# Rescheduling record placement, the record load, two normalisation passes and the pool engine's first scatter in the pipelined GNN and MoE loop

A Trainium2 kernel in raw Bass, reviewed for correctness before it was run.

## The reference

~~~python
import numpy as np
import jax
import jax.numpy as jnp
def _softmax(x, axis=-1):
    return jax.nn.softmax(x, axis=axis)
def _gelu(x):
    return jax.nn.gelu(x, approximate=True)
def _silu(x):
    return jax.nn.silu(x)
def _sigmoid(x):
    return jax.nn.sigmoid(x)
def _layernorm(x, axis=-1, eps=1e-05):
    m = jnp.mean(x, axis=axis, keepdims=True)
    v = jnp.var(x, axis=axis, keepdims=True)
    return (x - m) / jnp.sqrt(v + eps)
def _scatter_add(tgt, idx, src, axis=0):
    return tgt.at[idx].add(src)
def _segment_sum(src, seg, n):
    return jax.ops.segment_sum(src, seg, n)
kernel_name = 'mk_adj_ffn_d1_adj_r2_ae4b2f'
def setup_inputs(seed: int=0):
    np.random.seed(seed)
    _w = jnp.asarray
    def _rec_inputs():
        import jax
        import jax.numpy as jnp
        _gk = jax.random.key(seed)
        x = -0.0005207 + 1.001 * jax.random.normal(jax.random.fold_in(_gk, 1), (8, 1024, 128), jnp.float32)
        _a = jax.random.bernoulli(jax.random.fold_in(_gk, 2), 0.00390625, (1024, 1024))
        _a = jnp.logical_or(_a, jnp.swapaxes(_a, -1, -2))
        _a = jnp.logical_or(_a, jnp.eye(1024, dtype=bool))
        adj = _a.astype(jnp.int32)
        return (x, adj)
    x, adj = _rec_inputs()
    def _L0_gnn_setup():
        import jax, jax.numpy as jnp
        import numpy as np
        import math
        CHUNK = 128
        NUM_HEADS = 4
        EPS = 1e-05
        key = jax.random.key(seed)
        ks = jax.random.split(key, 12)
        B, N, F = (4, 1024, 128)
        x = jax.random.normal(ks[0], (B, N, F), dtype=jnp.float32)
        adj_matrix = jax.random.randint(ks[1], (N, N), 0, 2, dtype=jnp.int32)
        s = 1.0 / math.sqrt(F)
        Wq = jax.random.normal(ks[2], (F, F), dtype=jnp.float32) * s
        bq = jnp.zeros((F,), dtype=jnp.float32)
        Wk = jax.random.normal(ks[3], (F, F), dtype=jnp.float32) * s
        bk = jnp.zeros((F,), dtype=jnp.float32)
        Wv = jax.random.normal(ks[4], (F, F), dtype=jnp.float32) * s
        bv = jnp.zeros((F,), dtype=jnp.float32)
        Wo = jax.random.normal(ks[5], (F, F), dtype=jnp.float32) * s
        bo = jnp.zeros((F,), dtype=jnp.float32)
        gamma = jnp.ones((F,), dtype=jnp.float32)
        beta = jnp.zeros((F,), dtype=jnp.float32)
        return {'x': x, 'adj_matrix': adj_matrix, 'Wq': Wq, 'bq': bq, 'Wk': Wk, 'bk': bk, 'Wv': Wv, 'bv': bv, 'Wo': Wo, 'bo': bo, 'gamma': gamma, 'beta': beta}
    _L0_gnn_all = _L0_gnn_setup()
    _L0_gnn_in = {k: v for k, v in _L0_gnn_all.items() if k in ('Wq', 'bq', 'Wk', 'bk', 'Wv', 'bv', 'Wo', 'bo', 'gamma', 'beta')}
    del _L0_gnn_all
    def _L0_ffn_setup():
        import jax, jax.numpy as jnp
        import numpy as np
        D_MODEL = 128
        EXPERT_DIM = 256
        NUM_EXPERTS = 8
        TOP_K = 2
        SEQ_LEN = 1024
        BATCH = 2
        key = jax.random.key(seed)
        ks = jax.random.split(key, 8)
        s = 0.02
        x = jax.random.normal(ks[0], (SEQ_LEN, BATCH, D_MODEL), dtype=jnp.float32)
        Wg = jax.random.normal(ks[1], (D_MODEL, NUM_EXPERTS), dtype=jnp.float32) * s
        bg = jax.random.normal(ks[2], (NUM_EXPERTS,), dtype=jnp.float32) * s
        bias = jnp.zeros((NUM_EXPERTS,), dtype=jnp.float32)
        W1 = jax.random.normal(ks[3], (NUM_EXPERTS, D_MODEL, EXPERT_DIM), dtype=jnp.float32) * s
        b1 = jax.random.normal(ks[4], (NUM_EXPERTS, EXPERT_DIM), dtype=jnp.float32) * s
        W2 = jax.random.normal(ks[5], (NUM_EXPERTS, EXPERT_DIM, D_MODEL), dtype=jnp.float32) * s
        b2 = jax.random.normal(ks[6], (NUM_EXPERTS, D_MODEL), dtype=jnp.float32) * s
        return {'x': x, 'Wg': Wg, 'bg': bg, 'bias': bias, 'W1': W1, 'b1': b1, 'W2': W2, 'b2': b2}
    _L0_ffn_all = _L0_ffn_setup()
    _L0_ffn_in = {k: v for k, v in _L0_ffn_all.items() if k in ('Wg', 'bg', 'bias', 'W1', 'b1', 'W2', 'b2')}
    del _L0_ffn_all
    return {'x': x, 'adj': adj, 'L0_gnn_Wq': _L0_gnn_in['Wq'], 'L0_gnn_bq': _L0_gnn_in['bq'], 'L0_gnn_Wk': _L0_gnn_in['Wk'], 'L0_gnn_bk': _L0_gnn_in['bk'], 'L0_gnn_Wv': _L0_gnn_in['Wv'], 'L0_gnn_bv': _L0_gnn_in['bv'], 'L0_gnn_Wo': _L0_gnn_in['Wo'], 'L0_gnn_bo': _L0_gnn_in['bo'], 'L0_gnn_gamma': _L0_gnn_in['gamma'], 'L0_gnn_beta': _L0_gnn_in['beta'], 'L0_ffn_Wg': _L0_ffn_in['Wg'], 'L0_ffn_bg': _L0_ffn_in['bg'], 'L0_ffn_bias': _L0_ffn_in['bias'], 'L0_ffn_W1': _L0_ffn_in['W1'], 'L0_ffn_b1': _L0_ffn_in['b1'], 'L0_ffn_W2': _L0_ffn_in['W2'], 'L0_ffn_b2': _L0_ffn_in['b2']}
def reference(x, adj, L0_gnn_Wq, L0_gnn_bq, L0_gnn_Wk, L0_gnn_bk, L0_gnn_Wv, L0_gnn_bv, L0_gnn_Wo, L0_gnn_bo, L0_gnn_gamma, L0_gnn_beta, L0_ffn_Wg, L0_ffn_bg, L0_ffn_bias, L0_ffn_W1, L0_ffn_b1, L0_ffn_W2, L0_ffn_b2):
    import jax
    import jax.numpy as jnp
    def _L0_gnn_ref(x, adj_matrix, Wq, bq, Wk, bk, Wv, bv, Wo, bo, gamma, beta):
        import jax, jax.numpy as jnp
        import numpy as np
        import math
        CHUNK = 128
        NUM_HEADS = 4
        EPS = 1e-05
        B, N, Fin = x.shape
        H = NUM_HEADS
        Dout = Wq.shape[0]
        Dh = Dout // H
        Nc = N // CHUNK
        q = (x @ Wq.T + bq).reshape(B, N, H, Dh).transpose(0, 2, 1, 3)
        k = (x @ Wk.T + bk).reshape(B, N, H, Dh).transpose(0, 2, 1, 3)
        v = (x @ Wv.T + bv).reshape(B, N, H, Dh).transpose(0, 2, 1, 3)
        kc = k.reshape(B, H, Nc, CHUNK, Dh)
        vc = v.reshape(B, H, Nc, CHUNK, Dh)
        scores = jnp.einsum('bhnd,bhjcd->bhnjc', q, kc) / jnp.sqrt(jnp.asarray(Dh, dtype=q.dtype))
        scores = jnp.clip(scores, -10.0, 10.0)
        mask = adj_matrix.reshape(N, Nc, CHUNK)[None, None]
        scores = jnp.where(mask == 0, jnp.asarray(-10.0, scores.dtype), scores)
        attn = jax.nn.softmax(scores, axis=-1)
        ctx = jnp.einsum('bhnjc,bhjcd->bhnd', attn, vc)
        ctx = ctx.transpose(0, 2, 1, 3).reshape(B, N, Dout)
        out = ctx @ Wo.T + bo
        out = out + x
        mu = jnp.mean(out, axis=-1, keepdims=True)
        var = jnp.mean(jnp.square(out - mu), axis=-1, keepdims=True)
        out = (out - mu) * jax.lax.rsqrt(var + EPS) * gamma + beta
        return out
    def _L0_ffn_ref(x, Wg, bg, bias, W1, b1, W2, b2):
        import jax, jax.numpy as jnp
        import numpy as np
        D_MODEL = 128
        EXPERT_DIM = 256
        NUM_EXPERTS = 8
        TOP_K = 2
        SEQ_LEN = 1024
        BATCH = 2
        x_flat = x.reshape(-1, D_MODEL)
        gate_logits = x_flat @ Wg + bg + bias
        topk_vals, topk_idx = jax.lax.top_k(gate_logits, TOP_K)
        topk_w = jax.nn.softmax(topk_vals, axis=-1)
        combine = (jax.nn.one_hot(topk_idx, NUM_EXPERTS, dtype=x.dtype) * topk_w[..., None]).sum(axis=1)
        h = jax.nn.relu(jnp.einsum('td,edh->teh', x_flat, W1) + b1)
        y = jnp.einsum('teh,ehd->ted', h, W2) + b2
        out = jnp.einsum('ted,te->td', y, combine)
        return out.reshape(x.shape)
    x = x + _L0_gnn_ref(_layernorm(x, axis=-1), adj, L0_gnn_Wq, L0_gnn_bq, L0_gnn_Wk, L0_gnn_bk, L0_gnn_Wv, L0_gnn_bv, L0_gnn_Wo, L0_gnn_bo, L0_gnn_gamma, L0_gnn_beta)
    x = x + _L0_ffn_ref(_layernorm(x, axis=-1), L0_ffn_Wg, L0_ffn_bg, L0_ffn_bias, L0_ffn_W1, L0_ffn_b1, L0_ffn_W2, L0_ffn_b2)
    return x
_drawn_inputs = setup_inputs
def setup_inputs(seed=0):
    import zlib
    import numpy as np
    out = dict(_drawn_inputs(seed))
    spreads = {'L0_gnn_bq': (0.0, 0.566),
     'L0_gnn_bk': (0.0, 2.0),
     'L0_gnn_bv': (0.0, 0.1),
     'L0_gnn_bo': (0.0, 0.331),
     'L0_gnn_gamma': (1.0, 0.2),
     'L0_gnn_beta': (0.0, 0.1),
     'L0_ffn_bias': (0.0, 0.454)}
    factors = {'L0_ffn_Wg': 2.89,
     'L0_ffn_bg': 8.0,
     'L0_ffn_W1': 3.163,
     'L0_ffn_b1': 29.758,
     'L0_ffn_b2': 6.473}
    for name, (base, spread) in spreads.items():
        noise = np.random.default_rng([zlib.crc32(name.encode()), seed]).standard_normal(out[name].shape)
        drawn = base * np.exp(spread * noise) if base else spread * noise
        out[name] = jnp.asarray(drawn.astype(out[name].dtype))
    for name, factor in factors.items():
        out[name] = (out[name] * factor).astype(out[name].dtype)
    return out
~~~

## The kernel before

This version passed the check below.

Parts that the change does not touch are left out, as marked.

~~~python
from contextlib import ExitStack
import numpy as np
import concourse.bass as bass
from concourse import mybir
F32 = mybir.dt.float32
F32R = mybir.dt.float32r
BF16 = mybir.dt.bfloat16
I32 = mybir.dt.int32
ALU = mybir.AluOpType
ACT = mybir.ActivationFunctionType
AX_X = mybir.AxisListType.X
P = 128
HEADS = 4
DH = P // HEADS
GROUPS = 32
LAG = 3
EPS = 1e-5
E_HI = float(np.exp(np.float32(10.0)))
E_LO = float(np.exp(np.float32(-10.0)))
FAR = 1.0e30
NO_EDGE = -float(2.0 ** 60)
ADDED = (0, 2, 4, 6)
BOUNDED = (1, 3, 5, 7)
STEPS = 19
TILE = 512
RANKS = 10
# ... lines 27 to 30 left out
def gnn_moe_kernel(nc, x, adjT, WqT, WkT, WvT, WoT, bq, bk, bv, bo, gamma, beta,
                   Wg, bg, bias, W1, b1, W2, b2, out):
    B, N, F = x.shape[0], adjT.shape[0], WqT.shape[0]
    KT = N // P
    HALF = N // 2
    E = Wg.shape[1]
    HID = W1.shape[2]
    NH = HID // P
    T = B * N
    REC = F + 2 * E
    REGION = T + TILE
    TILES = 2 * T // TILE + E
    AREAS = 2 * E
    SCALE = float(1.0 / np.sqrt(np.float32(DH)))
    ctx = ExitStack()
    with ctx:
        def sb(name, shape, dt=F32):
            return ctx.enter_context(nc.sbuf_tensor(name, shape, dt))
        def ps(name, shape, dt=F32):
            return ctx.enter_context(nc.psum_tensor(name, shape, dt))
        def sem(name):
            return ctx.enter_context(nc.semaphore(name))
        xn_dram = nc.dram_tensor("xn_scratch", [B, P, KT * F], F32, kind="Internal").ap()
        x1_dram = nc.dram_tensor("x1_scratch", [B, P, KT * F], F32, kind="Internal").ap()
        x3_dram = nc.dram_tensor("x3_scratch", [B, P, KT * F], F32, kind="Internal").ap()
        rec_dram = nc.dram_tensor("rec_scratch", [E * REGION + E * TILE, REC], F32, kind="Internal").ap()
        y_dram = nc.dram_tensor("y_scratch", [2 * T + AREAS * TILE, F], F32, kind="Internal").ap()
        pick_dram = nc.dram_tensor("pick_scratch", [TILES, E], F32, kind="Internal").ap()
        q_dram, k_dram = (nc.dram_tensor(f"{n}_scratch", [4, DH, HEADS, N], F32, kind="Internal").ap() for n in "qk")
        den_dram = nc.dram_tensor("den_scratch", [HEADS, KT, HALF], F32, kind="Internal").ap()
        rden_dram = nc.dram_tensor("rden_scratch", [HEADS, KT, HALF], F32, kind="Internal").ap()
# ... lines 62 to 225 left out
        FILLS = 12 + KT
        TABLE = 10 + E
# ... lines 228 to 239 left out
        def _(sp):
# ... lines 241 to 244 left out
            def store_parts(j, half, n):
                sp.wait_ge(pre_dve, 6 * j + 3 + 2 * n + half)
                cols = slice(half * HALF, (half + 1) * HALF)
                for row, src in enumerate(((q_hi, q_lo, q_hi, q_lo), (k_hi, k_hi, k_lo, k_lo))[n]):
                    sp.dma_start((q_dram, k_dram)[n][row, :, :, cols].rearrange("d h n -> h d n"),
                                 src[:, cols if n == 0 else slice(None)].bitcast(F32)).then_inc((q_stored, k_stored)[n][half], 16)
            def stack_q(j, half):
                sp.wait_ge(q_stored[half], 64 * j + 64)
# ... lines 253 to 288 left out
            hand_v(0, 0)
            def body(i, att, pre, first, second, third, fourth):
                if att:
                    hand_v(i, 1)
# ... lines 293 to 307 left out
                if second:
                    sp.wait_ge(x1_done, 2 * (i - 2) + 2)
                    sp.dma_start(x1_dram[bass.ds(i - 2, 1)].rearrange("a p n -> p (a n)"),
                                 x1[:].rearrange("p t f -> p (t f)")).then_inc(x1_stored, 16)
                if first:
                    sp.dma_start(xpost[:].rearrange("p t f -> p (t f)"),
# ... lines 314 to 318 left out
                if second:
                    sp.wait_ge(x3_done, KT * (i - 2) + KT)
                    sp.dma_start(x3_dram[bass.ds(i - 2, 1)].rearrange("a p n -> p (a n)"),
                                 x3[:].rearrange("p t f -> p (t f)")).then_inc(x3_stored, 16)
                if pre:
                    store_parts(i + 1, 1, 1)
# ... lines 325 to 339 left out
            def load_tile(k, u):
# ... lines 341 to 347 left out
                sp.dma_start(b1_t[u], b1[bass.ds(e, 1)].rearrange("a p n -> p (a n)")).then_inc(tile_in[u], 16)
                sp.dma_start(b2_t[u], b2[bass.ds(e, 1)].to_broadcast([P, F])).then_inc(tile_in[u], 16)
                sp.dma_start(pick2_t[u].rearrange("p (c e) -> p c e", e=E),
                             pick_dram[bass.ds(t, 1)].unsqueeze(1).to_broadcast([P, 2, E])).then_inc(tile_in[u], 16)
                sp.dma_start(rec_t[u], rec_dram[bass.ds(row, TILE)].rearrange("(a p) r -> p a r", p=P)).then_inc(tile_in[u], 16)
            for u in range(4):
# ... lines 354 to 371 left out
        def _(pe):
# ... lines 373 to 434 left out
            def turn_x3(j, half):
                pe.wait_ge(x3_done, KT * j + 4 * half + 4)
                for t in range(4):
                    mm = pe.transpose(side_ps[:, t * P:(t + 1) * P], x3[:, 4 * half + t, :], ident[:])
# ... lines 439 to 445 left out
            def ranks(j):
# ... lines 447 to 449 left out
                pe.matmul(side_ps[:, KT * E:2 * KT * E], ones[:], before[:, 0:KT, :].rearrange("p t e -> p (t e)"),
                          start=False, stop=True).then_inc(rank_mm, 1)
            pe.wait_ge(fills, FILLS)
            pe.wait_ge(wproj_in, 16 * 5)
# ... lines 454 to 456 left out
            pe.wait_ge(fill_dve, KT + len(BOUNDED) + 1)
            def body(i, att, pre, first, second, third, fourth):
                for g in range(GROUPS):
                    if att:
# ... lines 461 to 465 left out
                    if g == 1 and (third or fourth):
                        if third:
                            pe.wait_ge(x3T_done, 2 * (i - 3) + 2)
                            logits(i - 3)
                        if fourth:
                            ranks(i - 4)
                    if g == 3 and second:
                        if third:
                            pe.wait_ge(top_dve, STEPS * (i - 3) + 1)
                        else:
                            pe.wait_ge(pre_dve, 6 * i + 6)
                        project(i - 2, 1)
                    if pre and g in (6, 8, 10, 12, 14, 17):
                        u = (6, 8, 10, 12, 14, 17).index(g)
                        if u > 0:
                            before_prepare(i + 1, u)
                        elif second:
                            pe.wait_ge(o_done, 2 * (i - 2) + 2)
                        else:
                            before_prepare(i + 1, 0)
                        prepare(i + 1, u)
                    if g == 20 and first:
                        if isinstance(i, int) and i == 1:
                            pe.wait_ge(consts_in, 16 * 8)
                        if pre:
# ... lines 491 to 493 left out
                        project(i - 1, 0)
                    if g == 23 and pre:
                        if first:
                            pe.wait_ge(o_done, 2 * (i - 1) + 1)
                        else:
                            before_prepare(i + 1, 6)
                        prepare(i + 1, 6)
                    if g == 26 and second:
                        if pre:
                            pe.wait_ge(pre_dve, 6 * (i + 1) + 5)
                        elif first:
                            pe.wait_ge(o_done, 2 * (i - 1) + 1)
                        else:
                            pe.wait_ge(o_done, 2 * (i - 2) + 2)
                        turn_x3(i - 2, 0)
                    if g == 28 and pre:
                        if second:
                            pe.wait_ge(x3T_done, 2 * (i - 2) + 1)
                        else:
                            before_prepare(i + 1, 7)
                        prepare(i + 1, 7)
                    if g == 31 and second:
                        if pre:
                            pe.wait_ge(pre_dve, 6 * (i + 1) + 6)
                        else:
                            pe.wait_ge(x3T_done, 2 * (i - 2) + 1)
                        turn_x3(i - 2, 1)
            iterations(pe, body)
            pe.wait_ge(slot_dve, 6 * B)
            pe.matmul(side_ps[:, 0:E], ones[:], before[:, KT, :], start=True, stop=True).then_inc(rank_mm, 1)
            def turn_records(k, u):
                pe.wait_ge(tile_in[u], 96 * k + 96)
                at_least(pe, xT_done, 4 * k + u)
                for a in range(4):
                    mm = pe.transpose(side_ps[:, a * P:(a + 1) * P], rec_t[u][:, a, 0:F], ident[:])
                mm.then_inc(xT_mm, 1)
            def hidden_units(k, u):
                t, s = 4 * k + u, u % 2
                pe.wait_ge(xT_done, t + 1)
                at_least(pe, hid_done, NH * (t - 1))
                for h in range(NH):
                    mm = pe.matmul(score_ps[:, s, h, :], w1_t[u][:, h * P:(h + 1) * P], xT_t[s], start=True, stop=True)
                mm.then_inc(hid_mm, 1)
            def tile_output(k, u):
                t, s = 4 * k + u, u % 2
                pe.wait_ge(hid_done, NH * (t + 1))
                at_least(pe, y_dve, 4 * (t - 1))
                for a in range(4):
                    for h in range(NH):
                        mm = pe.matmul(ctx_ps[:, s, a * F:(a + 1) * F], hidden[:, s, h, a * P:(a + 1) * P],
# ... lines 544 to 564 left out
        def _(act):
            def exponentials(i, g):
                G = GROUPS * i + g
# ... lines 568 to 577 left out
            def copy_sums(i, half):
                U = 2 * i + half
# ... lines 580 to 582 left out
            def store_sums(i, half):
                U = 2 * i + half
# ... lines 585 to 589 left out
            def load_sums(i, half):
                U = 2 * i + half
# ... lines 592 to 594 left out
            def store_reciprocals(i, half):
                U = 2 * i + half
# ... lines 597 to 599 left out
            def spread_reciprocals(i, half):
                U = 2 * i + half
# ... lines 602 to 605 left out
                act.dma_start(rdenB[:].rearrange("p j n -> p (j n)"),
                              rden_dram.rearrange("h j n -> h (j n)").unsqueeze(1).to_broadcast([HEADS, DH, KT * HALF])
                              ).then_inc(rdenB_in, 16)
            def normalise(n, j, src, dst, done, tiles):
                for t in tiles:
                    act.activation(dst[:, t, :], src[:, t, :], ACT.Identity, bias=shift[n][:, t:t + 1],
# ... lines 612 to 617 left out
            def evacuate(j, u):
                act.wait_ge(pre_mm, 8 * j + u + 1)
                if u < 2:
                    act.activation(xnT[:, u * 512:(u + 1) * 512], side_ps[:], ACT.Copy).then_inc(pre_act, 1)
                else:
                    half, n = u % 2, u // 2 - 2
                    at_least(act, (q_in, k_in)[n][half], 16 * j)
                    if n == 1:
                        at_least(act, k_stored[1 - half], 64 * (j + half))
                    act.activation((q_hi[:, half * HALF:(half + 1) * HALF], k_hi[:])[n], side_ps[:], ACT.Identity,
                                   bias=(bq_c, bk_c)[n][:, 0:1]).then_inc(pre_act, 1)
            def copy_turned(j, half):
                act.wait_ge(g_mm, 3 * j + half + 1)
                act.activation(x3T[:, half * 512:(half + 1) * 512], side_ps[:], ACT.Copy).then_inc(x3T_done, 1)
            act.dma_start(wo[:], WoT).then_inc(consts_in, 16)
            act.dma_start(wg_sb[:], Wg).then_inc(consts_in, 16)
            for t, src in ((bv_b, bv), (bo_b, bo), (gamma_b, gamma), (beta_b, beta), (bg_b, bg), (bias_b, bias)):
                act.dma_start(t[:], src.rearrange("(a f) -> a f", a=1).to_broadcast([P, src.shape[0]])
                              ).then_inc(consts_in, 16)
            act.wait_ge(wproj_in, 16 * 5)
# ... lines 638 to 641 left out
            def body(i, att, pre, first, second, third, fourth):
                for g in range(GROUPS):
                    if att:
                        exponentials(i, g)
                        if g % 2 and 5 <= g <= 19:
                            copy_context(i, 0, (g - 5) // 2)
                        if g % 2 and g >= 21:
                            copy_context(i, 1, (g - 21) // 2)
                        if g == 18:
# ... lines 651 to 657 left out
                        if g == 28:
                            spread_reciprocals(i, 0)
                    if first:
                        if g in (1, 3):
                            copy_context(i - 1, 1, 6 + g // 2)
                        if g == 2:
                            copy_sums(i - 1, 1)
                        if g == 3:
                            store_sums(i - 1, 1)
                        if g == 5:
                            load_sums(i - 1, 1)
                        if g == 9:
                            store_reciprocals(i - 1, 1)
                        if g == 12:
                            spread_reciprocals(i - 1, 1)
                    if pre:
                        if g in (2, 3, 4, 5):
                            first_norm(i + 1, (2 * g - 4, 2 * g - 3))
                        if g in (6, 8, 14, 17, 23, 28):
                            evacuate(i + 1, {6: 0, 8: 1, 14: 4, 17: 5, 23: 6, 28: 7}[g])
                    if second:
                        if 8 <= g <= 11:
                            act.wait_ge(norm_ready[1], 4 * (i - 2) + 4)
                            normalise(1, i - 2, attn, attn, ln2_done, range(2 * (g - 8), 2 * (g - 7)))
                        if 22 <= g <= 25:
                            act.wait_ge(norm_ready[2], 4 * (i - 2) + 4)
                            at_least(act, g_mm, 3 * (i - 2))
                            at_least(act, x3_stored, 16 * (i - 2))
                            normalise(2, i - 2, x1, x3, x3_done, range(2 * (g - 22), 2 * (g - 21)))
                        if g == 26:
                            at_least(act, g_mm, 3 * (i - 2))
                            copy_turned(i - 2, 0)
                        if g == 31:
                            copy_turned(i - 2, 1)
                    if fourth and g == 1:
                        at_least(act, rec_stored, 32 * KT * (i - 4))
                        act.wait_ge(x3_stored, 16 * (i - 4) + 16)
                        act.dma_start(rec[:, :, 0:F], x3_dram[bass.ds(i - 4, 1)].rearrange("a p (t f) -> p (a t) f", f=F)
                                      ).then_inc(rec_in, 16)
                    if third and g == 17:
                        act.wait_ge(top_dve, STEPS * (i - 3) + 12)
                        act.activation(ed[:], dm[:], ACT.Exp).then_inc(ed_done, 1)
            iterations(act, body)
            def copy_turned_records(k, u):
                t = 4 * k + u
                act.wait_ge(xT_mm, t + 1)
                at_least(act, hid_mm, t - 1)
                act.activation(xT_t[u % 2], side_ps[:], ACT.Copy).then_inc(xT_done, 1)
            def relus(k, u):
                t, s = 4 * k + u, u % 2
                act.wait_ge(hid_mm, t + 1)
                at_least(act, y_mm, t - 1)
                for h in range(NH):
                    act.activation(hidden[:, s, h, :], score_ps[:, s, h, :], ACT.Relu,
                                   bias=b1_t[u][:, h:h + 1]).then_inc(hid_done, 1)
            act.wait_ge(clip_done, GROUPS * B)
# ... lines 714 to 728 left out
        def _(dve):
            def clip(i, g):
                half, kt = g // 16, g % 16 // 2
                G = GROUPS * i + g
# ... lines 733 to 737 left out
                else:
                    m = BOUNDED.index(kt)
                    dve.scalar_tensor_tensor(probs[:, g % 4], exps[:, g % 2], E_LO,
                                             clipmask[:, m:m + 1, half * HALF:(half + 1) * HALF].to_broadcast([P, 2, HALF]),
                                             ALU.max, ALU.min).then_inc(clip_done, 1)
            def statistics(n, j, src):
# ... lines 744 to 752 left out
                dve.wait_ge(stats[n], 4 * j + 2)
                dve.scalar_tensor_tensor(mdif2[n][:], mdif[n][:], 0.25, mdif[n][:], ALU.mult, ALU.mult).then_inc(stats[n], 1)
                dve.wait_ge(stats[n], 4 * j + 3)
                dve.scalar_tensor_tensor(var[n][:], vsum[n][:], 1.0 / F, mdif2[n][:], ALU.mult, ALU.add
                                         ).then_inc(stats[n], 1)
            def evacuate(j, u):
                if u < 4:
                    dve.wait_ge(pre_mm, 8 * j + u + 1)
                    at_least(dve, v_in[u - 2], 16 * j)
                    dve.tensor_tensor(vnew[:, 4 * (u - 2):4 * (u - 1), :],
                                      side_ps[:].rearrange("p (t f) -> p t f", t=4),
                                      bv_b[:].unsqueeze(1).to_broadcast([P, 4, F]), ALU.add).then_inc(pre_dve, 1)
                else:
                    half, n = u % 2, u // 2 - 2
# ... lines 767 to 771 left out
            def turn_over(j, half):
                U = 2 * j + half
# ... lines 774 to 776 left out
            def divide_contexts(j, half, n):
                U = 2 * j + half
# ... lines 779 to 782 left out
                dve.tensor_tensor(rdenB[:, kts, :], ctxu[:, KT * half + 2 * n:KT * half + 2 * n + 2, :],
                                  rdenB[:, kts, :], ALU.mult).then_inc(product_done, 1)
            def residual(j, half):
                dve.wait_ge(o_mm, 2 * j + half + 1)
# ... lines 787 to 790 left out
            def top_step(j, n):
# ... lines 792 to 795 left out
                if n == 1:
                    dve.wait_ge(g_mm, 3 * j + 3)
                    ins = dve.tensor_tensor(lg[:], side_ps[:, 0:KT * E].rearrange("p (t e) -> p t e", e=E),
                                            gateb[:].unsqueeze(1).to_broadcast([P, KT, E]), ALU.add)
                elif n == 2:
                    ins = dve.tensor_reduce(m1[:], lg[:], AX_X, ALU.max)
                elif n == 3:
                    ins = dve.tensor_tensor(eq[:], lg[:], lanes(m1), ALU.is_equal)
                elif n == 4:
                    ins = dve.tensor_tensor(cand[:], eq[:], ranks, ALU.mult)
                elif n == 5:
                    ins = dve.tensor_reduce(r1[:], cand[:], AX_X, ALU.max)
                elif n == 6:
                    ins = dve.tensor_tensor(oh1[:], ranks, lanes(r1), ALU.is_equal)
                elif n == 7:
                    ins = dve.scalar_tensor_tensor(lg2[:], oh1[:], -FAR, lg[:], ALU.mult, ALU.add)
                elif n == 8:
                    ins = dve.tensor_reduce(m2[:], lg2[:], AX_X, ALU.max)
                elif n == 9:
                    ins = dve.tensor_tensor(eq[:], lg2[:], lanes(m2), ALU.is_equal)
                elif n == 10:
                    ins = dve.tensor_tensor(cand[:], eq[:], ranks, ALU.mult)
                elif n == 11:
                    ins = dve.tensor_reduce(r2[:], cand[:], AX_X, ALU.max)
# ... lines 820 to 823 left out
                elif n == 14:
                    dve.wait_ge(ed_done, j + 1)
                    ins = dve.tensor_scalar(es[:], ed[:], 1.0, None, ALU.add)
                elif n == 15:
                    ins = dve.reciprocal(w1st[:], es[:])
                elif n == 16:
                    ins = dve.tensor_tensor(w2nd[:], ed[:], w1st[:], ALU.mult)
                elif n == 17:
                    ins = dve.tensor_tensor(cmb1[:], oh1[:], lanes(w1st), ALU.mult)
                elif n == 18:
                    ins = dve.tensor_tensor(cmb2[:], oh2[:], lanes(w2nd), ALU.mult)
                else:
                    ins = dve.tensor_tensor(comb[:], cmb1[:], cmb2[:], ALU.add)
                ins.then_inc(top_dve, 1)
            dve.wait_ge(xpre_in, 16)
            def count_tokens(j):
                dve.wait_ge(top_dve, STEPS * j + 13)
                at_least(dve, rank_mm, j)
                at_least(dve, count_dve, RANKS * j)
                dve.tensor_tensor(chosen[:], oh1[:], oh2[:], ALU.add).then_inc(count_dve, 1)
                dve.tensor_copy(before[:, 0, :], before[:, KT, :]).then_inc(count_dve, 1)
                for t in range(KT):
                    dve.wait_ge(count_dve, RANKS * j + 2 + t)
                    dve.tensor_tensor(before[:, t + 1, :], before[:, t, :], chosen[:, t, :], ALU.add).then_inc(count_dve, 1)
            def place_records(j):
                dve.wait_ge(rank_mm, j + 1)
                dve.wait_ge(top_dve, STEPS * j + STEPS)
                at_least(dve, slot_dve, 6 * j)
                at_least(dve, rec_stored, 32 * KT * j)
                dve.tensor_tensor(slot[:], side_ps[:, KT * E:2 * KT * E].rearrange("p (t e) -> p t e", e=E),
                                  region0[:].unsqueeze(1).to_broadcast([P, KT, E]), ALU.add)
                dve.tensor_copy(rec[:, :, F:F + E], comb[:])
                dve.scalar_tensor_tensor(rec[:, :, F + E:REC], oh2[:], float(T),
                                         token[:].unsqueeze(2).to_broadcast([P, KT, E]),
                                         ALU.mult, ALU.add).then_inc(slot_dve, 1)
                dve.wait_ge(slot_dve, 6 * j + 1)
                dve.tensor_scalar(token[:], token[:], float(N), None, ALU.add)
                dve.tensor_tensor(in1[:], slot[:], oh1[:], ALU.mult).then_inc(slot_dve, 1)
                dve.tensor_tensor(in2[:], slot[:], oh2[:], ALU.mult).then_inc(slot_dve, 1)
                dve.wait_ge(slot_dve, 6 * j + 3)
                dve.tensor_reduce(slot_f[:, 0, :], in1[:], AX_X, ALU.add).then_inc(slot_dve, 1)
                dve.tensor_reduce(slot_f[:, 1, :], in2[:], AX_X, ALU.add).then_inc(slot_dve, 1)
                dve.wait_ge(slot_dve, 6 * j + 5)
                dve.tensor_copy(slot_i[:], slot_f[:]).then_inc(slot_dve, 1)
            dve.wait_ge(xpre_in, 16)
            statistics(0, 0, xpre)
            for t in range(KT):
                dve.wait_ge(adj_in, 16 * KT)
                if t in ADDED:
                    dve.tensor_scalar(addmask[:, ADDED.index(t), :], adj_sb[:, t, :].bitcast(I32), 0.0, NO_EDGE,
                                      ALU.is_equal, ALU.mult).then_inc(fill_dve, 1)
                else:
                    dve.tensor_scalar(clipmask[:, BOUNDED.index(t), :], adj_sb[:, t, :].bitcast(I32), 0.0, E_HI,
                                      ALU.not_equal, ALU.mult).then_inc(fill_dve, 1)
            dve.wait_ge(fill_dve, KT)
            for m in range(len(BOUNDED)):
                dve.tensor_scalar(clipmask[:, m, :], clipmask[:, m, :], E_LO, None, ALU.max).then_inc(fill_dve, 1)
            dve.wait_ge(wproj_in, 16 * 5)
            dve.wait_ge(consts_in, 16 * 8)
            dve.tensor_tensor(gateb[:], bg_b[:], bias_b[:], ALU.add).then_inc(fill_dve, 1)
            for u in range(2, 8):
                evacuate(0, u)
            dve.wait_ge(fill_dve, KT + len(BOUNDED) + 1)
            dve.wait_ge(xpre_in, 32)
            statistics(0, 1, xpre)
            def body(i, att, pre, first, second, third, fourth):
                for g in range(GROUPS):
                    if att:
                        clip(i, g)
                        if g == 23:
                            turn_over(i, 0)
                    if first:
                        if g in (1, 3, 5, 7):
                            divide_contexts(i - 1, 0, g // 2)
                        if g == 7:
                            turn_over(i - 1, 1)
                        if g == 20:
                            residual(i - 1, 0)
                        if g in (16, 18, 20, 22):
                            divide_contexts(i - 1, 1, g // 2 - 8)
                    if fourth and g == 1:
                        place_records(i - 4)
                    if third:
                        if 1 <= g <= 13:
                            top_step(i - 3, g)
                        if g == 16:
                            count_tokens(i - 3)
                        if 18 <= g <= 23:
                            top_step(i - 3, g - 4)
                    if second:
                        if g == 3:
                            residual(i - 2, 1)
                        if g == 4:
                            dve.wait_ge(o_done, 2 * (i - 2) + 2)
                            statistics(1, i - 2, attn)
                        if g == 21:
                            dve.wait_ge(x1_done, 2 * (i - 2) + 2)
                            statistics(2, i - 2, x1)
                    if pre:
                        if g == 26 and (not isinstance(i, int) or i + 2 < B):
                            dve.wait_ge(xpre_in, 16 * (i + 2) + 16)
                            statistics(0, i + 2, xpre)
                        if g in (9, 11, 15, 17, 23, 28):
                            evacuate(i + 1, {9: 2, 11: 3, 15: 4, 17: 5, 23: 6, 28: 7}[g])
            iterations(dve, body, last=B - 3)
            at = lambda v, n: v.unsqueeze(1).to_broadcast([P, n, E])
            dve.wait_ge(rank_mm, B + 1)
            dve.wait_ge(tail_made, 5)
            dve.wait_ge(product_done, 8 * B)
            dve.tensor_copy(total, side_ps[:, 0:E]).then_inc(table_dve, 1)
            dve.wait_ge(table_dve, 1)
            dve.tensor_tensor(tail_f, total, region0[:], ALU.add)
            dve.tensor_tensor(more, total.unsqueeze(2).to_broadcast([P, E, T // TILE]),
                              bounds.unsqueeze(1).to_broadcast([P, E, T // TILE]), ALU.is_gt).then_inc(table_dve, 1)
            dve.wait_ge(table_dve, 2)
            dve.tensor_copy(tail_i, tail_f)
            dve.tensor_reduce(tiles_of, more, AX_X, ALU.add).then_inc(table_dve, 1)
            dve.wait_ge(table_dve, 3)
            dve.tensor_scalar(step_of, tiles_of, -float(TILE), float(REGION), ALU.mult, ALU.add)
            dve.tensor_copy(upto[:, 0:1], tiles_of[:, 0:1]).then_inc(table_dve, 1)
            for e in range(1, E):
                dve.wait_ge(table_dve, 3 + e)
                dve.tensor_tensor(upto[:, e:e + 1], upto[:, e - 1:e], tiles_of[:, e:e + 1], ALU.add).then_inc(table_dve, 1)
            dve.wait_ge(table_dve, 3 + E)
            dve.tensor_tensor(reached, index_t.unsqueeze(2).to_broadcast([P, TILES, E]), at(upto, TILES), ALU.is_ge)
            dve.tensor_scalar(beyond, index_t, upto[:, E - 1:E], None, ALU.subtract).then_inc(table_dve, 1)
            dve.wait_ge(table_dve, 4 + E)
            dve.tensor_tensor(weighed, reached, at(step_of, TILES), ALU.mult)
            dve.tensor_reduce(expert_f, reached, AX_X, ALU.add)
            dve.tensor_scalar(pick[:, :, 0], reached[:, :, 0], -1.0, 1.0, ALU.mult, ALU.add)
            dve.tensor_tensor(pick[:, :, 1:E], reached[:, :, 0:E - 1], reached[:, :, 1:E], ALU.subtract
                              ).then_inc(table_dve, 1)
            dve.wait_ge(table_dve, 5 + E)
            dve.tensor_reduce(start_f, weighed, AX_X, ALU.add)
            dve.tensor_scalar(expert_f, expert_f, float(E - 1), None, ALU.min).then_inc(table_dve, 1)
            dve.wait_ge(table_dve, 6 + E)
            dve.tensor_tensor(weighed, beyond.unsqueeze(2).to_broadcast([P, TILES, E]), at(index_e, TILES),
# ... lines 961 to 967 left out
            def finish_tile(k, u):
# ... lines 969 to 974 left out
                dve.tensor_tensor(y_t[u], ctx_ps[:, s, :].rearrange("p (a f) -> p a f", a=4),
                                  b2_t[u].unsqueeze(1).to_broadcast([P, 4, F]), ALU.add).then_inc(y_dve, 1)
                dve.wait_ge(y_dve, 4 * t + 2)
                dve.tensor_copy(row_t[u], wd_t[s][:, :, 1]).then_inc(y_dve, 1)
# ... lines 979 to 993 left out
        def _(pool):
# ... lines 995 to 1020 left out
            fill(idle_fill, E, idle_made)
            def scale_and_shift(n, j, used):
                pool.wait_ge(stats[n], 4 * j + 4)
                at_least(pool, used, KT * j)
# ... lines 1025 to 1027 left out
                pool.wait_ge(norm_ready[n], 4 * j + 2)
                pool.tensor_tensor(nm[n][:], mean2[n][:], rstd[n][:], ALU.mult).then_inc(norm_ready[n], 1)
                pool.wait_ge(norm_ready[n], 4 * j + 3)
                pool.tensor_tensor(shift[n][:], nm[n][:], mhalf8[:], ALU.mult).then_inc(norm_ready[n], 1)
            pool.wait_ge(fills, FILLS)
            scale_and_shift(0, 0, xn_done)
            scale_and_shift(0, 1, xn_done)
            pool.wait_ge(consts_in, 16 * 8)
            def sum_key_tiles(j, half):
                U = 2 * j + half
# ... lines 1038 to 1041 left out
                pool.wait_ge(sum_done, 3 * U + 2)
                at_least(pool, o_mm, 2 * (j - 1) + half + 1)
                pool.tensor_tensor(ctxn[:, half * HALF:(half + 1) * HALF], rdenB[:, 0, :], rdenB[:, 1, :], ALU.add
                                   ).then_inc(sum_done, 1)
            def scatter_records(j, tiles):
                for t in tiles:
                    for n in range(2):
                        pool.indirect_dma_start(rec_dram, bass.IndirectOffsetOnAxis(ap=slot_i[:, n, t:t + 1], axis=0),
                                                rec[:, t, :], None
                                                ).then_inc(rec_stored, 16)
            def prepare_table():
                pool.wait_ge(product_done, 8 * B)
                pool.wait_ge(sum_done, 6 * B)
                fill(tail_fill, 0, tail_made)
                for v, step in ((index_t, 1), (index_e, 1), (bounds, TILE)):
                    pool.iota(v, pattern=[[step, v.shape[1]]], base=0, channel_multiplier=0,
                              allow_small_or_imprecise_dtypes=True).then_inc(tail_made, 1)
            def body(i, att, pre, first, second, third, fourth):
                wide = lambda v: v[:].unsqueeze(1).to_broadcast([P, KT, F])
                if isinstance(i, int) and i == B + 3:
                    prepare_table()
                if fourth:
                    pool.wait_ge(fills, FILLS)
                    pool.wait_ge(slot_dve, 6 * (i - 4) + 6)
                    pool.wait_ge(rec_in, 16 * (i - 4) + 16)
                    scatter_records(i - 4, (0, 1))
                if second:
                    scale_and_shift(1, i - 2, ln2_done)
                if first:
                    sum_key_tiles(i - 1, 0)
                if first:
                    pool.wait_ge(post_in, 16 * (i - 1) + 16)
                    pool.tensor_tensor(xnpost[:], xnpost[:], wide(bo_b), ALU.add).then_inc(xnb_done, 1)
                if second:
                    pool.wait_ge(ln2_done, KT * (i - 2) + KT)
                    pool.tensor_tensor(attn[:], attn[:], wide(gamma_b), ALU.mult).then_inc(x1_done, 1)
                    pool.wait_ge(x1_done, 2 * (i - 2) + 1)
                    pool.wait_ge(xpb_done, (i - 2) + 1)
                    at_least(pool, x3_done, KT * (i - 2))
                    at_least(pool, x1_stored, 16 * (i - 2))
                    pool.tensor_tensor(x1[:], attn[:], xpost[:], ALU.add).then_inc(x1_done, 1)
                if fourth:
                    scatter_records(i - 4, (2, 3))
                if second:
                    scale_and_shift(2, i - 2, x3_done)
                if first:
                    pool.wait_ge(xpost_in, 16 * (i - 1) + 16)
                    pool.tensor_tensor(xpost[:], xpost[:], wide(beta_b), ALU.add).then_inc(xpb_done, 1)
                    sum_key_tiles(i - 1, 1)
                if fourth:
                    scatter_records(i - 4, (4, 5, 6, 7))
                if pre and (not isinstance(i, int) or i + 2 < B):
                    scale_and_shift(0, i + 2, xn_done)
            iterations(pool, body, last=B - 3)
            def pick_weights(k, u):
                pool.wait_ge(tile_in[u], 96 * k + 96)
                pool.tensor_tensor(picked[u % 2], rec_t[u][:, :, F:REC],
                                   pick2_t[u].unsqueeze(1).to_broadcast([P, 4, 2 * E]), ALU.mult).then_inc(picked_done, 1)
            def scatter_outputs(k, last):
                for u in range(4):
# ... lines 1102 to 1106 left out
                    for a in range(4):
                        pool.indirect_dma_start(y_dram, bass.IndirectOffsetOnAxis(ap=row_t[u][:, a:a + 1], axis=0),
                                                y_t[u][:, a, :], None).then_inc(y_stored[u], 16)
            pick_weights(0, 0)
            with pool.Fori(0, TILES // 4 - 1) as k:
                scatter_outputs(k, False)
            scatter_outputs(TILES // 4 - 1, True)
_INS = ["x", "adjT", "WqT", "WkT", "WvT", "WoT", "bq", "bk", "bv", "bo", "gamma", "beta",
        "Wg", "bg", "bias", "W1", "b1", "W2", "b2"]
def kernel(x, adj, L0_gnn_Wq, L0_gnn_bq, L0_gnn_Wk, L0_gnn_bk, L0_gnn_Wv, L0_gnn_bv, L0_gnn_Wo, L0_gnn_bo,
# ... lines 1117 to 1119 left out
    B, N, F = x.shape
    E, _, HID = L0_ffn_W1.shape
    KT, NH = N // P, HID // P
# ... lines 1123 to 1137 left out
    args = [nc.dram_tensor(f"in_{n}", laid[n].shape, mybir.dt.from_np(laid[n].dtype), kind="ExternalInput").ap()
            for n in _INS]
    out = nc.dram_tensor("out_0", (B, P, KT * F), F32, kind="ExternalOutput").ap()
# ... lines 1141 to 1144 left out
~~~

## The change

The change moves work off the crowded start of each pipeline trip. The read of the rank sums out of PSUM becomes its own step, `slots_of`, at group 1, and the rest of `place_records` moves to group 5. The record load on the scalar engine moves to group 7, both normalisations start one group later, and the pool engine computes shifts and context sums before its first scatter. After the loop, TensorE waits only for the last slot read before it forms the totals.

~~~diff
--- before.py
+++ after.py
@@ -518,9 +518,9 @@
                         else:
                             pe.wait_ge(x3T_done, 2 * (i - 2) + 1)
                         turn_x3(i - 2, 1)
             iterations(pe, body)
-            pe.wait_ge(slot_dve, 6 * B)
+            pe.wait_ge(slot_dve, 6 * (B - 1) + 1)
             pe.matmul(side_ps[:, 0:E], ones[:], before[:, KT, :], start=True, stop=True).then_inc(rank_mm, 1)
             def turn_records(k, u):
                 pe.wait_ge(tile_in[u], 96 * k + 96)
                 at_least(pe, xT_done, 4 * k + u)
@@ -675,22 +675,22 @@
                             first_norm(i + 1, (2 * g - 4, 2 * g - 3))
                         if g in (6, 8, 14, 17, 23, 28):
                             evacuate(i + 1, {6: 0, 8: 1, 14: 4, 17: 5, 23: 6, 28: 7}[g])
                     if second:
-                        if 8 <= g <= 11:
+                        if 9 <= g <= 12:
                             act.wait_ge(norm_ready[1], 4 * (i - 2) + 4)
-                            normalise(1, i - 2, attn, attn, ln2_done, range(2 * (g - 8), 2 * (g - 7)))
-                        if 22 <= g <= 25:
+                            normalise(1, i - 2, attn, attn, ln2_done, range(2 * (g - 9), 2 * (g - 8)))
+                        if 23 <= g <= 26:
                             act.wait_ge(norm_ready[2], 4 * (i - 2) + 4)
                             at_least(act, g_mm, 3 * (i - 2))
                             at_least(act, x3_stored, 16 * (i - 2))
-                            normalise(2, i - 2, x1, x3, x3_done, range(2 * (g - 22), 2 * (g - 21)))
+                            normalise(2, i - 2, x1, x3, x3_done, range(2 * (g - 23), 2 * (g - 22)))
                         if g == 26:
                             at_least(act, g_mm, 3 * (i - 2))
                             copy_turned(i - 2, 0)
                         if g == 31:
                             copy_turned(i - 2, 1)
-                    if fourth and g == 1:
+                    if fourth and g == 7:
                         at_least(act, rec_stored, 32 * KT * (i - 4))
                         act.wait_ge(x3_stored, 16 * (i - 4) + 16)
                         act.dma_start(rec[:, :, 0:F], x3_dram[bass.ds(i - 4, 1)].rearrange("a p (t f) -> p (a t) f", f=F)
                                       ).then_inc(rec_in, 16)
@@ -844,24 +844,24 @@
                 dve.tensor_copy(before[:, 0, :], before[:, KT, :]).then_inc(count_dve, 1)
                 for t in range(KT):
                     dve.wait_ge(count_dve, RANKS * j + 2 + t)
                     dve.tensor_tensor(before[:, t + 1, :], before[:, t, :], chosen[:, t, :], ALU.add).then_inc(count_dve, 1)
+            def slots_of(j):
+                dve.wait_ge(rank_mm, j + 1)
+                at_least(dve, slot_dve, 6 * j)
+                dve.tensor_tensor(slot[:], side_ps[:, KT * E:2 * KT * E].rearrange("p (t e) -> p t e", e=E),
+                                  region0[:].unsqueeze(1).to_broadcast([P, KT, E]), ALU.add).then_inc(slot_dve, 1)
             def place_records(j):
-                dve.wait_ge(rank_mm, j + 1)
                 dve.wait_ge(top_dve, STEPS * j + STEPS)
-                at_least(dve, slot_dve, 6 * j)
+                dve.wait_ge(slot_dve, 6 * j + 1)
                 at_least(dve, rec_stored, 32 * KT * j)
-                dve.tensor_tensor(slot[:], side_ps[:, KT * E:2 * KT * E].rearrange("p (t e) -> p t e", e=E),
-                                  region0[:].unsqueeze(1).to_broadcast([P, KT, E]), ALU.add)
                 dve.tensor_copy(rec[:, :, F:F + E], comb[:])
                 dve.scalar_tensor_tensor(rec[:, :, F + E:REC], oh2[:], float(T),
-                                         token[:].unsqueeze(2).to_broadcast([P, KT, E]),
-                                         ALU.mult, ALU.add).then_inc(slot_dve, 1)
-                dve.wait_ge(slot_dve, 6 * j + 1)
-                dve.tensor_scalar(token[:], token[:], float(N), None, ALU.add)
+                                         token[:].unsqueeze(2).to_broadcast([P, KT, E]), ALU.mult, ALU.add)
                 dve.tensor_tensor(in1[:], slot[:], oh1[:], ALU.mult).then_inc(slot_dve, 1)
                 dve.tensor_tensor(in2[:], slot[:], oh2[:], ALU.mult).then_inc(slot_dve, 1)
                 dve.wait_ge(slot_dve, 6 * j + 3)
+                dve.tensor_scalar(token[:], token[:], float(N), None, ALU.add)
                 dve.tensor_reduce(slot_f[:, 0, :], in1[:], AX_X, ALU.add).then_inc(slot_dve, 1)
                 dve.tensor_reduce(slot_f[:, 1, :], in2[:], AX_X, ALU.add).then_inc(slot_dve, 1)
                 dve.wait_ge(slot_dve, 6 * j + 5)
                 dve.tensor_copy(slot_i[:], slot_f[:]).then_inc(slot_dve, 1)
@@ -901,8 +901,10 @@
                             residual(i - 1, 0)
                         if g in (16, 18, 20, 22):
                             divide_contexts(i - 1, 1, g // 2 - 8)
                     if fourth and g == 1:
+                        slots_of(i - 4)
+                    if fourth and g == 5:
                         place_records(i - 4)
                     if third:
                         if 1 <= g <= 13:
                             top_step(i - 3, g)
@@ -1059,17 +1061,17 @@
             def body(i, att, pre, first, second, third, fourth):
                 wide = lambda v: v[:].unsqueeze(1).to_broadcast([P, KT, F])
                 if isinstance(i, int) and i == B + 3:
                     prepare_table()
+                if second:
+                    scale_and_shift(1, i - 2, ln2_done)
+                if first:
+                    sum_key_tiles(i - 1, 0)
                 if fourth:
                     pool.wait_ge(fills, FILLS)
                     pool.wait_ge(slot_dve, 6 * (i - 4) + 6)
                     pool.wait_ge(rec_in, 16 * (i - 4) + 16)
                     scatter_records(i - 4, (0, 1))
-                if second:
-                    scale_and_shift(1, i - 2, ln2_done)
-                if first:
-                    sum_key_tiles(i - 1, 0)
                 if first:
                     pool.wait_ge(post_in, 16 * (i - 1) + 16)
                     pool.tensor_tensor(xnpost[:], xnpost[:], wide(bo_b), ALU.add).then_inc(xnb_done, 1)
                 if second:
~~~

## The check

The check is the build for the chip, then a run in the instruction-level simulator with its race detector on. The run must end, and the outputs must be finite and agree with the reference within bounds. The ways it can end:

A. it passes
B. a data race: two accesses to the same memory (SBUF, PSUM or DRAM) that nothing orders, a PSUM bank conflict among them
C. a semaphore race: a wait that different increments can meet, or an increment or clear that is not ordered with a wait and can change what the wait sees
D. deadlock or hang: instructions wait on each other for ever, whether the build finds the cycle, the simulator stops, or the run times out
E. NaN or inf turns up in an output or on the way
F. wrong values: finite, but they differ from the reference by more than the check allows
G. a read of memory that was never written or still holds another tile's data, or an access out of bounds
H. the build refuses the kernel: no space, an operand or instruction that the hardware rules do not allow, or a check of the builder such as low-precision accumulation
I. the chip stops the program with an error

## The review, before the run

**Count of `slot_dve`.** One trip formerly gave six increments: the `rec` scalar_tensor_tensor, `in1`, `in2`, two reduces and the `slot_i` copy. Now `slots_of` gives one, the scalar_tensor_tensor gives none, and the other five stay, so it is still six. `6 * j + 1` means slot written, `6 * j + 3` means both products done, and `6 * j + 5` means both reduces done. The pool wait `6 * (i - 4) + 6` still means `slot_i` is written. All increments come from one in-order engine.

**`side_ps`, the place of least trust.** Ranks occupy columns 64 to 127 and logits 0 to 63. After them TensorE overwrites the bank in `project(i - 2, 1)` at g == 3, which waits on `top_dve >= STEPS * (i - 3) + 1`. `slots_of(i - 4)` is issued at g == 1 before `top_step(i - 3, 1)`, so that increment comes from a later VectorE instruction than the slot read. VectorE no longer waits on its own slot read in between.

The earlier kernel already let a later increment stand for earlier work. It wrote `slot` without an increment, put one on a later instruction, and then read `slot` after that wait. `tail_f` and `more` do the same.

At i = B+2 there is no `second`, so no projection follows. At i = B+3 only `fourth` remains.

**TensorE after the loop.** With B = 8 the wait falls from 48 to 43, which only `slots_of(7)` reaches. It covers the last read of the bank before the totals matmul writes to it. `before[:, KT, :]` was written in trip B+2, earlier in VectorE's order. `rank_mm >= B + 1` no longer implies that `place_records(7)` has finished. VectorE still issues the table work after it, and the first table write, `total`, would have to share storage with `slot_f` or `slot_i` to matter. The second is ruled out, since the scatters still read it.

**`oh1`, `oh2`, `comb` in use for two batches.** `place_records(i - 4)` at g == 5 stands before `top_step(i - 3, 5)`. Steps 1 to 4 have written `lg`, `m1`, `eq` and `cand` only. `oh1` is overwritten at step 6, `oh2` in the elided steps between 11 and 14, and `comb` at step 19. The wait `6 * j + 3` finishes every read of the first two beforehand. The remaining doubt is storage: if `in1` or `in2` shared bytes with `cand`, step 5 would reduce wrong data. Separate names suggest they do not.

**`token`.** The add now follows `6 * j + 3`. The scalar_tensor_tensor that reads `token` is older than both products, so its read is complete. The next batch's read is ordered by `6 * j + 5`.

**`rec` and `slot_i`.** The wait `rec_stored >= 32 * KT * j` still precedes the VectorE writes and the ACT load. Batch j's scatters cannot add to that count early, because they need `rec_in` and `slot_dve` of batch j. The load and the VectorE writes touch different columns.

**Cycles among engines.** In trip i, pool first needs `stats[1]` (VectorE g == 4), then the contexts from g = 1, 3, 5, 7, then `slot_dve` (g == 5) and `rec_in` (ACT g == 7). For `place_records`, VectorE at g == 5 waits only on top steps and scatters from the previous trip, and on its own slot step, products and reduces. For the record load, ACT at g == 7 waits only on older stores and scatters. ACT at g == 9 needs `norm_ready[1]`, which pool now makes first. No arrow points back.

**Shifted normalisations.** Groups 9 to 12 and 23 to 26 each still cover tiles 0 to 7. At g == 26 the last two tiles precede `copy_turned`. TensorE's first turn needs four tiles, ready after g == 24, and its second, at g == 31, needs all eight. SP's store of `x3` needs g == 26, ahead of the g == 28 evacuation.

**Numerics and legality.** The operands and arithmetic are unchanged; no new shapes, dtypes or allocations appear. `region0` and `token` are still read after `rank_mm`, behind TensorE's `fills` wait.

Chances: A 88%, B 4%, C 1%, D 3%, E 0.5%, F 2%, G 0.5%, H 0.5%, I 0.5%.

Forecast: A.

## The result

The version passed the check.

## An earlier try

An earlier version of this change failed with a data race:

~~~text
RaceCondition: Single-core race (core 0)
WRITE(token) without proper synchronization with prior op READ(token) which is DVE instruction #396, but this WRITE is only synchronized with DVE instructions through #391.
Prior Instruction I-6947 : DVE TensorScalarPtr out=[dt.float32@rec_set+136:[[1152, 128], [144, 8], [1, 8]]] in=[dt.float32@oh2_set:[[64, 128], [1, 64]], 8192, dt.float32@token_set:[[8, 128], [1, 8], [0, 8]]] op0=AluOpType.mult reverse0=False op1=AluOpType.add reverse1=False apply_transpose=False is_tensor_scalar_addr=False is_scalar_tensor_tensor=True is_tensor_tensor_scan=False negate_second_output=False 
Current Instruction I-6948 : DVE TensorScalarPtr out=[dt.float32@token_set:[[8, 128], [1, 8]]] in=[dt.float32@token_set:[[8, 128], [1, 8]], 1024] op0=AluOpType.add reverse0=False op1=AluOpType.bypass reverse1=False apply_transpose=False is_tensor_scalar_addr=False is_scalar_tensor_tensor=False is_tensor_tensor_scan=False negate_second_output=False 
~~~

From that version to this one:

~~~diff
--- before.py
+++ after.py
@@ -673,23 +673,23 @@
                     if pre:
                         if g in (2, 3, 4, 5):
                             first_norm(i + 1, (2 * g - 4, 2 * g - 3))
                         if g in (6, 8, 14, 17, 23, 28):
                             evacuate(i + 1, {6: 0, 8: 1, 14: 4, 17: 5, 23: 6, 28: 7}[g])
                     if second:
                         if 9 <= g <= 12:
                             act.wait_ge(norm_ready[1], 4 * (i - 2) + 4)
                             normalise(1, i - 2, attn, attn, ln2_done, range(2 * (g - 9), 2 * (g - 8)))
-                        if 22 <= g <= 25:
+                        if 23 <= g <= 26:
                             act.wait_ge(norm_ready[2], 4 * (i - 2) + 4)
                             at_least(act, g_mm, 3 * (i - 2))
                             at_least(act, x3_stored, 16 * (i - 2))
-                            normalise(2, i - 2, x1, x3, x3_done, range(2 * (g - 22), 2 * (g - 21)))
+                            normalise(2, i - 2, x1, x3, x3_done, range(2 * (g - 23), 2 * (g - 22)))
                         if g == 26:
                             at_least(act, g_mm, 3 * (i - 2))
                             copy_turned(i - 2, 0)
                         if g == 31:
                             copy_turned(i - 2, 1)
                     if fourth and g == 7:
                         at_least(act, rec_stored, 32 * KT * (i - 4))
                         act.wait_ge(x3_stored, 16 * (i - 4) + 16)
                         act.dma_start(rec[:, :, 0:F], x3_dram[bass.ds(i - 4, 1)].rearrange("a p (t f) -> p (a t) f", f=F)
@@ -851,22 +851,22 @@
                 dve.tensor_tensor(slot[:], side_ps[:, KT * E:2 * KT * E].rearrange("p (t e) -> p t e", e=E),
                                   region0[:].unsqueeze(1).to_broadcast([P, KT, E]), ALU.add).then_inc(slot_dve, 1)
             def place_records(j):
                 dve.wait_ge(top_dve, STEPS * j + STEPS)
                 dve.wait_ge(slot_dve, 6 * j + 1)
                 at_least(dve, rec_stored, 32 * KT * j)
                 dve.tensor_copy(rec[:, :, F:F + E], comb[:])
                 dve.scalar_tensor_tensor(rec[:, :, F + E:REC], oh2[:], float(T),
                                          token[:].unsqueeze(2).to_broadcast([P, KT, E]), ALU.mult, ALU.add)
-                dve.tensor_scalar(token[:], token[:], float(N), None, ALU.add)
                 dve.tensor_tensor(in1[:], slot[:], oh1[:], ALU.mult).then_inc(slot_dve, 1)
                 dve.tensor_tensor(in2[:], slot[:], oh2[:], ALU.mult).then_inc(slot_dve, 1)
                 dve.wait_ge(slot_dve, 6 * j + 3)
+                dve.tensor_scalar(token[:], token[:], float(N), None, ALU.add)
                 dve.tensor_reduce(slot_f[:, 0, :], in1[:], AX_X, ALU.add).then_inc(slot_dve, 1)
                 dve.tensor_reduce(slot_f[:, 1, :], in2[:], AX_X, ALU.add).then_inc(slot_dve, 1)
                 dve.wait_ge(slot_dve, 6 * j + 5)
                 dve.tensor_copy(slot_i[:], slot_f[:]).then_inc(slot_dve, 1)
             dve.wait_ge(xpre_in, 16)
             statistics(0, 0, xpre)
             for t in range(KT):
                 dve.wait_ge(adj_in, 16 * KT)
                 if t in ADDED:
~~~

## Which parts matter

Each of these was run through the same check:

- the change without its part at lines 522 to 522 (from `pe.wait_ge(slot_dve, 6 * B)`) of the kernel before: passed the check
- the change without its part at lines 679 to 686 (from `if 8 <= g <= 11:`) of the kernel before: passed the check

## Why

The change takes two things away from the batch. The read of the ranks becomes `slots_of`, with its own increment. The scalar_tensor_tensor that reads `token` loses its increment. Batch j still gives six increments of `slot_dve`: one in `slots_of`, then `in1`, `in2`, two reduces and `slot_i`. The pool wait `6 * (i - 4) + 6` keeps its meaning. It also covers that scalar_tensor_tensor's write to `rec`, which VectorE issues earlier.

**`token`.** This is the riskiest place, and the earlier try decides it. In the kernel before, the scalar_tensor_tensor itself carried the increment, and `dve.wait_ge(slot_dve, 6 * j + 1)` stood between it and `dve.tensor_scalar(token[:], token[:], float(N), None, ALU.add)`. In the change, `6 * j + 1` is given by `slots_of`, before that read is issued.

The earlier try left the add directly after the scalar_tensor_tensor. The tool refused it: the write was "only synchronized with DVE instructions through #391", while the read of `token` was instruction #396. Program order on one engine did not count as order.

The present version puts the add after `dve.wait_ge(slot_dve, 6 * j + 3)`. The third increment belongs to `in2`, which VectorE issues after the scalar_tensor_tensor. The detector accepts a wait on that later increment as covering the earlier read. The next read of `token`, one batch later, is behind `6 * j + 5`, whose increments come from the two reduces issued after the add.

The two versions also differ in the second normalisation, at groups 22 to 25 against 23 to 26. The run that keeps both normalisations at their old groups, 8 to 11 and 22 to 25, also passed. The shift is therefore not what cured the race, in agreement with the message, which names `token`.

**`side_ps`.** `slots_of(i - 4)` reads the ranks after `dve.wait_ge(rank_mm, j + 1)`. In trips that have `second`, TensorE next overwrites the bank with `project(i - 2, 1)` at g == 3, after `pe.wait_ge(top_dve, STEPS * (i - 3) + 1)`. VectorE issues `top_step(i - 3, 1)` later in the same g == 1, so its increment covers the slot read too. With `slots_of` called after `top_step`, that increment would not have covered the read, and no other printed wait orders it before the projection (not run).

After the loop, B is 8, so `6 * (B - 1) + 1` is 43. Batches 0 to 6 give 42, and `slots_of(7)` gives the next. A threshold of 42 would be met before the last slot read (not run). The version with `pe.wait_ge(slot_dve, 6 * B)`, or 48, passed as well, so the lower count is an earlier start and not a needed repair.

**`oh1`, `oh2`, `comb`.** At g == 5, `place_records(i - 4)` comes before `top_step(i - 3, 5)`. The first overwrite among these is `oh1` in step 6. The waits for `6 * j + 3` and `6 * j + 5` have by then covered the reads by `in1`, `in2`, the copy and the scalar_tensor_tensor. Moving `place_records` to g == 6 would still precede step 6 in code order; at g == 7 it would read the next batch's `oh1` (both not run).

**`rec` and the cycle among engines.** Both the VectorE writes and the load on the scalar engine wait for `32 * KT * j`, that is 256 per finished batch: eight tiles, two scatters each, 16 per scatter. Batch j's scatters cannot add to that count early, because they wait for `rec_in` and `slot_dve` of batch j. In a trip the pool engine now does `scale_and_shift(1, ...)` and `sum_key_tiles` before its first scatter. The scatters that `place_records` waits for at g == 5 are those of earlier batches, so that wait does not depend on this trip's first scatter.

The evidence does not isolate the moves of the record load, of `place_records` or of the pool order; they were run only together. The waits in the omitted lines of `ranks`, `top_step` and `store_sums` are covered by the passing run alone.

## On a chip

The pass does not show whether the new order is faster on a chip; no timing is shown. The argument for `token` and `side_ps` rests on a completed later VectorE instruction implying that the earlier ones have completed, which agrees with the strict FIFO order and the completion-attached increments that the Trainium skill's PSUM page describes; no chip run is shown.

## The review in hindsight

The forecast was right. The step that decided it was: "The add now follows `6 * j + 3`. The scalar_tensor_tensor that reads `token` is older than both products, so its read is complete." It is the very point on which the earlier try failed. The review also found support in the kernel before, which wrote `slot` without an increment and relied on one from a later instruction, and which treats `tail_f` the same way.

One real weakness is the ranking. The review named `side_ps` as the place of least trust and treated `token`, correctly, in three sentences. The diff shows why `token` was closer to a fault: the scalar_tensor_tensor lost its `.then_inc(slot_dve, 1)`, and the old wait `6 * j + 1` now belongs to an instruction before it. Only the position of the add below the `6 * j + 3` wait keeps it ordered.

## What to carry to other kernels

When an increment moves from one instruction to another, list every access that the old increment covered and find the wait that now covers each, write-after-read on the same engine included. An overwrite of an operand on the same VectorE queue directly after its reader was refused as a race. The same overwrite behind a wait on a later instruction's increment passed. Recount the meaning of each threshold, because an unchanged total can hide a changed owner.
